# A change to a kernel

A Trainium2 kernel in Tile for eight cores. Each change is traced through the code before it is run; then its result is given, and at the end why.

## The inputs

From the reference program:

~~~python
kernel_name = 'mk_macaron_d1_jaxref_r8_591c04'
~~~

The reference program's inputs, by name, type and shape, before any split over the cores:

~~~text
L0_attn_x: bfloat16 [4, 512, 128]
L0_attn_Wa: bfloat16 [128, 16]
L0_attn_ba: bfloat16 [16]
L0_attn_We: bfloat16 [128, 16]
L0_attn_be: bfloat16 [16]
L0_attn_Wi: bfloat16 [128, 128]
L0_attn_Wo: bfloat16 [128, 128]
L0_attn_Wv: bfloat16 [128, 128]
L0_attn_Wout: bfloat16 [128, 128]
L0_attn_chi: bfloat16 [16]
L0_attn_beta_p: bfloat16 [16]
L0_attn_iv_p: bfloat16 [16]
L0_attn_ov_p: bfloat16 [16]
L0_ffn_gate_w: bfloat16 [128, 8]
L0_ffn_Wg: bfloat16 [8, 128, 256]
L0_ffn_Wu: bfloat16 [8, 128, 256]
L0_ffn_Wd: bfloat16 [8, 256, 128]
~~~

## The kernel

This version passes the check below. Lines that stand in the diff are not repeated here, as marked.

~~~python
# ... lines 1 to 3 stand in the diff
from concourse import mybir
from concourse.libnrt import (
    PhysicalAddress,
    get_dma_mask_from_physical,
    logical_to_physical_core_id,
    TRN2_NUM_CORES_PER_NODE as NODE,
)
BF = mybir.dt.bfloat16
F16 = mybir.dt.float16
F32 = mybir.dt.float32
# ... lines 14 to 24 stand in the diff
    c32[:, :128] = np.eye(128)
    for r in range(N_ROUNDS):
        step = float(FAN) ** -(r + 1)
        c32[:, 128 + r] = -(p % 16 + 1) * step
        c32[p, 136 + 8 * r + p // 16] = step
    c16 = np.zeros((128, 4, 128), np.float16)
    c16[:, 0] = np.eye(128)
    c16[:, 1] = (p[:, None] // 16 == p[None, :] // 16)
    for g in range(4):
        c16[p, 3, 16 * g + 4 * g + p // 32] = 1.0
    for j in p:
        c16[j, 2, j ^ 4] = -1.0 if j % 8 < 4 else 1.0
    return c32, c16
def kernel(tc, ins, outs):
    nc = tc.nc
    out = outs[0]
    V, S, T, G = nc.vector, nc.scalar, nc.tensor, nc.gpsimd
    ET = mybir.EngineType
    def route(arm, rank):
        node = arm.logical - arm.logical % 8
        pd = logical_to_physical_core_id((node + rank) % NODE, arm.node_id_4, trn_type="TRN2")
        pa = PhysicalAddress.from_phys(pd, node_id=arm.node_id_4)
        return pa, get_dma_mask_from_physical(arm.pa.phys, pd)
    def peer_send(cc, dst, src, sem):
        n = None
        for arm in tc.SwitchCoreId([ET.Pool], n=4 * NODE):
            pa, mask = route(arm, arm.logical % 8 ^ 1)
            k = bin(mask).count("1")
            assert n in (None, k)
            n = k
            cc.remote_dma(dst, src, remote_sem=sem, pid=pa.pnc, routing_id=pa.rid, dma_engine_mask=mask)
        cc.wait_inc(sem, n, acquire=[dst])
# ... lines 57 to 62 stand in the diff
        tc.sbuf_pool(name="rot", bufs=3) as rp,
        tc.psum_pool(name="psA", bufs=2) as pA,
        tc.psum_pool(name="psB", bufs=1) as pB,
        tc.psum_pool(name="psM", bufs=2) as pM,
# ... lines 67 to 90 stand in the diff
        nc.sync.dma_start(out=wqk[:, 1], in_=ins["L0_attn_Wo"][:, :])
        wv = cp.tile([128, 160], BF, name="wv")
        nc.sync.dma_start(out=wv[:, 0:128], in_=ins["L0_attn_Wv"][:, :])
        nc.sync.dma_start(out=wv[:, 128:144], in_=ins["L0_attn_We"][:, :])
        nc.sync.dma_start(out=wv[:, 144:160], in_=ins["L0_attn_Wa"][:, :])
        wo = cp.tile([128, 128], BF, name="wo")
        nc.sync.dma_start(out=wo[:], in_=ins["L0_attn_Wout"][:, :])
        brow = cp.tile([1, 160], BF, name="brow")
# ... lines 99 to 110 stand in the diff
        gw = cp.tile([128, 8], F32, name="gw")
        onesrow = cp.tile([1, 128], BF, name="onesrow")
        G.memset(onesrow[:], 1.0)
        eps = cp.tile([128, 1], F32, name="eps")
        G.memset(eps[:], 1e-5)
        wqkz = cp.tile([128, 2, 16, 32], BF, name="wqkz")
        G.memset(wqkz[:], 0.0)
# ... lines 118 to 200 stand in the diff
                cnt = wp.tile([128, N_ROUNDS], F32, name="cnt" + nm)
                ind = wp.tile([128, N_ROUNDS], F32, name="ind" + nm)
                ind16 = wp.tile([128, N_ROUNDS], F16, name="ind16" + nm)
                junk = wp.tile([128, 512], BF, name="junk" + nm)
# ... lines 205 to 214 stand in the diff
                tb = pM.tile([128, 512], F32, name="m", tag="m")
                def update(r):
                    last = r + 1 == N_ROUNDS
                    if not last:
                        V.tensor_scalar(out=ind16[:, r : r + 1], in0=cnt[:, r : r + 1], scalar1=-257.0, scalar2=None, op0=ALU.is_ge)
                        jp = pM.tile([128, 512], F32, name="m", tag="m")
                        T.matmul(jp[:, 0:1], lhsT=blk, rhs=ind16[:, r : r + 1], start=True, stop=True)
                    V.tensor_scalar(out=ind[:, r : r + 1], in0=cnt[:, r : r + 1], scalar1=-257.0, scalar2=None, op0=ALU.is_ge)
                    T.matmul(tb[:, 0:8], lhsT=ind[:, r : r + 1].to_broadcast([128, 128]),
                             rhs=c32[:, 136 + 8 * r : 144 + 8 * r], start=(r == 0), stop=last)
                    if not last:
                        step = -(float(FAN) ** -(r + 1))
                        V.scalar_tensor_tensor(out=thr[:, r + 1 : r + 2], in0=jp[:, 0:1], scalar=step,
                                               in1=bas[:, r : r + 1], op0=ALU.mult, op1=ALU.add)
                        V.scalar_tensor_tensor(out=lo[:, r + 1 : r + 2], in0=jp[:, 0:1], scalar=step,
                                               in1=lo[:, r : r + 1], op0=ALU.mult, op1=ALU.add)
                        if r + 2 < N_ROUNDS:
                            V.tensor_tensor(out=bas[:, r + 1 : r + 2], in0=lo[:, r + 1 : r + 2], in1=njv(r + 2), op=ALU.add)
# ... lines 233 to 328 stand in the diff
                pv = ps[:, 0 : 2 * n].rearrange("p (t n) -> p t n", n=n)
                for t in range(2):
                    T.matmul(pv[:, t], lhsT=src[:, t * 128 : (t + 1) * 128], rhs=wv[:, 0:n], start=True, stop=False)
                    T.matmul(pv[:, t], lhsT=onesrow[:], rhs=brow[:, 0:n], start=False, stop=True)
                ez = wp.tile([128, 2, n - 128], F32, name=f"ez{i}")
                S.activation(out=ez[:], in_=pv[:, :, 128:n], func=AF.Exp, scale=-1.0)
                V.tensor_scalar(out=ez[:], in0=ez[:], scalar1=1.0, scalar2=None, op0=ALU.add)
                ex = wp.tile([128, 2, 16], F32, name=f"ex{i}")
                V.reciprocal(ex[:], ez[:, :, 0:16])
                for t in range(2):
                    V.tensor_tensor(out=va[i][:, t, :, 0:8],
                                    in0=pv[:, t, 0:128].rearrange("p (h d) -> p h d", d=8),
                                    in1=ex[:, t].unsqueeze(2).to_broadcast([128, 16, 8]), op=ALU.mult)
# ... lines 342 to 349 stand in the diff
            def scores(u):
                i, pr = units[u]
                sps[u] = sp = pA.tile([128, 2, 2, 256], F32, name="a", tag="a")
                for kt in range(2):
                    for z in range(2):
                        hd = 2 * pr + z
                        g, r = hd // 4, hd % 4
                        rows = slice(32 * r, 32 * r + 32)
                        T.matmul(sp[:, z, kt], lhsT=kT[i][rows, g, kt * 128 : (kt + 1) * 128], rhs=qT[rows, g],
                                 start=True, stop=True, tile_position=(32 * r, 0))
            def attend(u):
                i, pr = units[u]
                pe = rp.tile([128, 2, 2, 256], BF, name="pe")
                S.activation(out=pe[:], in_=sps[u][:], func=AF.Exp, scale=float(1.0 / np.sqrt(8.0)))
                return pe
            def weigh(u, pe):
                i, pr = units[u]
                for z in range(2):
                    hd = 2 * pr + z
                    for kt in range(2):
                        for qt in range(2):
                            T.matmul(av[:, qt, hd, 0:10], lhsT=pe[:, z, kt, qt * 128 : (qt + 1) * 128],
                                     rhs=va[i][:, kt, hd], start=(u == 0 and z == kt == qt == 0), stop=True,
                                     skip_group_check=True)
            sq = wp.tile([128, 3, 4, 256], F16, name="sq")
            nm = wp.tile([16, 3], F32, name="nm")
            bad = wp.tile([16, 1], F32, name="bad")
            badi = wp.tile([1, 1], mybir.dt.int32, name="badi")
            def norms(k, src):
                V.tensor_tensor(out=sq[:, k], in0=src[:], in1=src[:], op=ALU.mult)
                ps = pM.tile([128, 512], F32, name="m", tag="m")
                for g in range(4):
                    T.matmul(ps[0:16, 0:256], lhsT=c16[:, 3, 16 * g : 16 * g + 16], rhs=sq[:, k, g],
                             start=(g == 0), stop=(g == 3))
                V.tensor_reduce(out=nm[:, k : k + 1], in_=ps[0:16, 0:256], op=ALU.max, axis=AX)
            def range_flag():
                V.tensor_tensor(out=nm[:, 1:2], in0=nm[:, 1:2], in1=nm[:, 2:3], op=ALU.max)
                V.tensor_tensor(out=nm[:, 0:1], in0=nm[:, 0:1], in1=nm[:, 1:2], op=ALU.mult)
# ... lines 388 to 394 stand in the diff
                sc = float(1.0 / np.sqrt(8.0))
                for hd in range(16):
                    g, r = hd // 4, hd % 4
                    rows = slice(32 * r, 32 * r + 32)
                    for qt in range(2):
                        sp = pA.tile([128, 2, 256], F32, name="s2", tag="a")
                        for i in range(2):
                            T.matmul(sp[:, i], lhsT=qT[rows, g, qt * 128 : (qt + 1) * 128], rhs=kT[i][rows, g],
                                     start=True, stop=True, tile_position=(32 * r, 0))
                        mx = rp.tile([128, 1], F32, name="mx")
                        V.tensor_reduce(out=mx[:], in_=sp[:], op=ALU.max, axis=mybir.AxisListType.XY, negate=True)
                        V.tensor_scalar(out=mx[:], in0=mx[:], scalar1=sc, scalar2=None, op0=ALU.mult)
                        pq = rp.tile([128, 2, 256], F16, name="pq")
                        S.activation(out=pq[:], in_=sp[:], func=AF.Exp, scale=sc, bias=mx[:])
                        tp = pM.tile([128, 4, 128], F16, name="m2", tag="m")
                        for k in range(4):
                            T.transpose(tp[:, k], pq[:, k // 2, (k % 2) * 128 : (k % 2) * 128 + 128], id16)
                        pk = rp.tile([128, 4, 128], F16, name="pk")
                        V.tensor_copy(pk[:], tp[:])
# ... lines 414 to 443 stand in the diff
            dn = wp.tile([128, 2, 16], F32, name="dn")
            V.tensor_tensor(out=dn[:], in0=apr[:], in1=av[:, :, :, 9], op=ALU.mult)
            V.tensor_tensor(out=dn[:], in0=dn[:], in1=av[:, :, :, 8], op=ALU.add)
            V.reciprocal(dn[:], dn[:])
            o = wp.tile([128, 2, 16, 8], F16, name="o")
            oTp = pM.tile([128, 256], F16, name="m2", tag="m")
            oT = wp.tile([128, 256], F16, name="oT")
            ao = pM.tile([128, 512], F32, name="m", tag="m")
            x2 = wp.tile([128, 2, 128], F32, name="x2")
            for t in range(2):
                V.tensor_tensor(out=o[:, t], in0=av[:, t, :, 0:8], in1=dn[:, t].unsqueeze(2).to_broadcast([128, 16, 8]),
                                op=ALU.mult)
                T.transpose(oTp[:, t * 128 : (t + 1) * 128], o[:, t].rearrange("p h d -> p (h d)"), id16)
            V.tensor_copy(oT[:], oTp[:])
# ... lines 458 to 464 stand in the diff
                                       op0=ALU.mult, op1=ALU.add)
            n_eng = 8
            for arm in tc.SwitchCoreId([ET.Pool], n=4 * NODE):
                me = arm.logical % 8
                if me == 0:
                    G.tensor_copy(gath[:, 0], xf[:])
                    cc.wait_inc(cc.sems[3], 7 * n_eng, acquire=[gath[:]])
                else:
                    pa, mask = route(arm, 0)
                    eng = [i for i in range(16) if mask >> i & 1][:n_eng]
                    assert len(eng) == n_eng
                    cc.remote_dma(gath[:, me], xf[:], remote_sem=cc.sems[3], pid=pa.pnc, routing_id=pa.rid,
                                  dma_engine_mask=sum(1 << i for i in eng))
        for q, eng in ((0, nc.sync), (1, nc.scalar)):
            eng.dma_start(
                out=out[2 * q : 2 * q + 2].rearrange("b (h p c) d -> p (b h) (c d)", h=2, c=2),
                in_=gath[:, 4 * q : 4 * q + 4],
            )
~~~

## The check

Each version is built for the chip and then run in the instruction-level simulator with its race detector on. The run must end, and the outputs must be finite and agree with the reference within bounds. A version can fail by a data race, a semaphore race, a deadlock, NaN or inf, wrong values, a read of memory that it has not written, or a refusal by the build. The simulator fills memory that was never written with NaN and refuses most reads of bytes that still belong to an earlier tile. Tile gives a tile its slot at its first write; tiles of one tag take their slots in the order in which the code first writes them, while other ready work may be reordered; a deadlock over slots is found when the kernel is built.

## Change 1, to the kernel above

~~~diff
--- before.py
+++ after.py
@@ -1,3 +1,4 @@
+import ml_dtypes
 import numpy as np
 import concourse.bass as bass
 import concourse.tile as tile
@@ -14,11 +15,12 @@
 ALU = mybir.AluOpType
 AF = mybir.ActivationFunctionType
 AX = mybir.AxisListType.X
+BF_NP = ml_dtypes.bfloat16
 N_ROUNDS = 5
 FAN = 17
 SAFE = 64.0
 def input_shard_spec():
-    return {"L0_attn_x": (("core_a", "core_b"), "hbm", None)}
+    return {"L0_attn_x": (("core_a", "core_b"), None, None)}
 def _consts():
     p = np.arange(128)
     c32 = np.zeros((128, 128 + 8 + 8 * N_ROUNDS), np.float32)
@@ -57,6 +59,7 @@
     c32_np, c16_np = _consts()
     c32_d = nc.inline_tensor(c32_np, name="c32")
     c16_d = nc.inline_tensor(c16_np, name="c16")
+    idb_d = nc.inline_tensor(np.eye(128).astype(BF_NP), name="idb")
     with (
         tc.sbuf_pool(name="const", bufs=1) as cp,
         tc.sbuf_pool(name="work", bufs=1) as wp,
@@ -67,24 +70,35 @@
     ):
         wrm = cp.tile([128, 512], BF, name="wrm")
         V.memset(wrm[:], 0.0)
-        S.preload_act_table_set("natural_log_exp_and_others")
-        xb = cp.tile([128, 2, 128], BF, name="xb")
-        nc.sync.dma_start(out=xb[:], in_=ins["L0_attn_x"][0].rearrange("(p c) d -> p c d", c=2))
+        xb = cp.tile([128, 4, 128], BF, name="xb")
+        for arm in tc.SwitchCoreId([ET.SP], n=4 * NODE):
+            for k in range(2):
+                hf = arm.logical % 2 ^ k
+                nc.sync.dma_start(
+                    out=xb[:, 2 * k : 2 * k + 2],
+                    in_=ins["L0_attn_x"][0, 256 * hf : 256 * hf + 256].rearrange("(p c) d -> p c d", c=2))
+        idb = cp.tile([128, 128], BF, name="idb")
+        nc.scalar.dma_start(out=idb[:], in_=idb_d[:, :])
+        gwb = cp.tile([128, 8], BF, name="gwb")
+        nc.scalar.dma_start(out=gwb[:], in_=ins["L0_ffn_gate_w"][:, :])
         c32 = cp.tile([128, 136 + 8 * N_ROUNDS], F32, name="c32s")
         nc.scalar.dma_start(out=c32[:], in_=c32_d[:, :])
-        gwb = cp.tile([128, 8], BF, name="gwb")
-        nc.sync.dma_start(out=gwb[:], in_=ins["L0_ffn_gate_w"][:, :])
+        c16 = cp.tile([128, 4, 128], F16, name="c16s")
+        nc.scalar.dma_start(out=c16[:], in_=c16_d[:, :, :])
+        S.preload_act_table_set("natural_log_exp_and_others")
         wg = cp.tile([128, 8, 256], BF, name="wg")
         wu = cp.tile([128, 8, 256], BF, name="wu")
         wd = cp.tile([128, 8, 2, 128], BF, name="wd")
-        c16 = cp.tile([128, 4, 128], F16, name="c16s")
         def load_experts(q):
             es = slice(4 * q, 4 * q + 4)
             nc.sync.dma_start(out=wg[:, es], in_=ins["L0_ffn_Wg"][es].rearrange("e d i -> d e i"))
             nc.sync.dma_start(out=wu[:, es], in_=ins["L0_ffn_Wu"][es].rearrange("e d i -> d e i"))
             nc.sync.dma_start(out=wd[:, es], in_=ins["L0_ffn_Wd"][es].rearrange("e (p h) d -> p e h d", h=2))
         load_experts(0)
-        nc.sync.dma_start(out=c16[:], in_=c16_d[:, :, :])
+        prm = cp.tile([128, 4], BF, name="prm")
+        for i, nm in enumerate(["L0_attn_beta_p", "L0_attn_iv_p", "L0_attn_ov_p", "L0_attn_chi"]):
+            src = ins[nm][:].unsqueeze(1).unsqueeze(2).to_broadcast([16, 8, 1])
+            nc.sync.dma_start(out=prm[:, i : i + 1], in_=src)
         load_experts(1)
         wqk = cp.tile([128, 2, 128], BF, name="wqk")
         nc.sync.dma_start(out=wqk[:, 0], in_=ins["L0_attn_Wi"][:, :])
@@ -99,12 +113,8 @@
         G.memset(brow[:], 0.0)
         nc.sync.dma_start(out=brow[:, 128:144], in_=ins["L0_attn_be"][:].unsqueeze(0))
         nc.sync.dma_start(out=brow[:, 144:160], in_=ins["L0_attn_ba"][:].unsqueeze(0))
-        prm = cp.tile([128, 4], BF, name="prm")
-        for i, nm in enumerate(["L0_attn_beta_p", "L0_attn_iv_p", "L0_attn_ov_p", "L0_attn_chi"]):
-            src = ins[nm][:].unsqueeze(1).unsqueeze(2).to_broadcast([16, 8, 1])
-            nc.sync.dma_start(out=prm[:, i : i + 1], in_=src)
         id32 = c32[:, 0:128]
-        ones32 = cp.tile([16, 1], F32, name="ones32")
+        ones32 = cp.tile([128, 128], F32, name="ones32")
         G.memset(ones32[:], 1.0)
         id16 = c16[:, 0]
         blk = c16[:, 1]
@@ -118,83 +128,119 @@
         va = [wp.tile([128, 2, 16, 10], F16, name=f"va{i}") for i in range(2)]
         for i in range(2):
             G.memset(va[i][:, :, :, 9:10], 1.0)
-        affo = [wp.tile([128, 2, 8], F32, name=f"affo{i}") for i in range(2)]
+        affo = wp.tile([128, 2, 8], F32, name="affo")
         xTo = wp.tile([128, 256], F16, name="xTo")
         gath = wp.tile([128, 8, 256], BF, name="gath")
         V.memzero(gath[:])
         with tc.collective(
             replica_groups=[list(range(8))],
-            shared_outs=[affo[0][:], affo[1][:], xTo[:], gath[:]],
+            shared_outs=[affo[:], xTo[:], gath[:]],
             sems=4,
         ) as cc, tc.manual_schedule(engines={ET.PE, ET.Activation, ET.DVE, ET.Pool}):
             wps = pM.tile([128, 512], F32, name="m", tag="m")
-            for _ in range(12):
+            for _ in range(4):
                 T.matmul(wps[:], lhsT=wrm[:, 0:128], rhs=wrm[:], start=True, stop=True)
-            def layernorm_T(x, nm, want32):
-                st = wp.tile([128, 2, 6], F32, name="st" + nm)
-                mv = wp.tile([128, 2, 2], F32, name="mv" + nm)
-                rs = wp.tile([128, 2], F32, name="rs" + nm)
-                for t in range(2):
+            def rstd(rs, mv):
+                S.activation(out=rs, in_=mv, func=AF.Ln, bias=eps[:])
+                S.activation(out=rs, in_=rs, func=AF.Exp, scale=-0.5)
+            def center_gate():
+                V.tensor_copy(gw[:], gwb[:])
+                ps = pM.tile([128, 512], F32, name="m", tag="m")
+                T.matmul(ps[:, 0:8], lhsT=ones32[:], rhs=gw[:], start=True, stop=True)
+                V.scalar_tensor_tensor(out=gw[:], in0=ps[:, 0:8], scalar=-1.0 / 128, in1=gw[:], op0=ALU.mult, op1=ALU.add)
+            def ffn(x, nt, idx, nm, tail):
+                full = nt == 4
+                st = wp.tile([128, nt, 6], F32, name="st" + nm)
+                mv = wp.tile([128, nt, 2], F32, name="mv" + nm)
+                rs = wp.tile([128, nt], F32, name="rs" + nm)
+                x32 = wp.tile([128, nt, 128], F32, name="x32" + nm)
+                raw = pM.tile([128, nt, 128], x.dtype, name="m", tag="m")
+                for t in range(nt):
+                    T.transpose(raw[:, t], x[:, t], idx)
+                for t in range(nt):
                     V.bn_stats(st[:, t], x[:, t])
-                for t in range(2):
+                for t in range(nt):
                     V.bn_aggr(mv[:, t], st[:, t])
-                S.activation(out=rs[:], in_=mv[:, :, 1], func=AF.Ln, bias=eps[:])
-                S.activation(out=rs[:], in_=rs[:], func=AF.Exp, scale=-0.5)
-                xn = wp.tile([128, 2, 128], F32, name="xn" + nm)
-                ps = pM.tile([128, 512], F32, name="m", tag="m")
-                for t in range(2):
-                    V.tensor_scalar(out=xn[:, t], in0=x[:, t], scalar1=mv[:, t, 0:1], scalar2=rs[:, t : t + 1],
-                                    op0=ALU.subtract, op1=ALU.mult)
-                    T.transpose(ps[:, t * 128 : (t + 1) * 128], xn[:, t], id32)
-                x32 = None
-                if want32:
-                    x32 = wp.tile([128, 256], F32, name="x32" + nm)
-                    S.copy(x32[:], ps[:, 0:256])
-                x16 = wp.tile([128, 256], F16, name="x16" + nm)
-                V.tensor_copy(x16[:], ps[:, 0:256])
-                return x16, x32
-            def ffn(x, nm, ao, sem, after_silu):
-                x16, x32 = layernorm_T(x, nm, True)
+                if full:
+                    center_gate()
+                S.copy(x32[:], raw[:])
+                rstd(rs[:], mv[:, :, 1])
                 lg = pM.tile([128, 512], F32, name="m", tag="m")
-                for t in range(2):
-                    T.matmul(lg[:, 8 * t : 8 * t + 8], lhsT=x32[:, t * 128 : (t + 1) * 128], rhs=gw[:],
-                             start=True, stop=True)
-                mx = wp.tile([128, 2], F32, name="mx" + nm)
-                lgv = lg[:, 0:16].rearrange("p (t e) -> p t e", e=8)
-                V.tensor_reduce(out=mx[:], in_=lgv, op=ALU.max, axis=AX, negate=True)
-                aff = wp.tile([128, 2, 8], F32, name="aff" + nm)
-                den = wp.tile([128, 2], F32, name="den" + nm)
-                for t in range(2):
-                    S.activation(out=aff[:, t], in_=lgv[:, t], func=AF.Exp, bias=mx[:, t : t + 1])
+                lgv = lg[:, 0 : 8 * nt].rearrange("p (t e) -> p t e", e=8)
+                for t in range(nt):
+                    T.matmul(lgv[:, t], lhsT=x32[:, t], rhs=gw[:], start=True, stop=True)
+                mx = wp.tile([128, nt], F32, name="mx" + nm)
+                z = wp.tile([128, nt, 8], F32, name="z" + nm)
+                aff = wp.tile([128, nt, 8], F32, name="aff" + nm)
+                den = wp.tile([128, nt], F32, name="den" + nm)
+                bc = lambda a: a.unsqueeze(2).to_broadcast([128, nt, 8])
+                V.tensor_reduce(out=mx[:], in_=lgv, op=ALU.max, axis=AX)
+                V.tensor_tensor(out=z[:], in0=lgv, in1=bc(mx[:]), op=ALU.subtract)
+                V.tensor_tensor(out=z[:], in0=z[:], in1=bc(rs[:]), op=ALU.mult)
+                S.activation(out=aff[:], in_=z[:], func=AF.Exp)
+                if full:
+                    sigmoids()
                 S.preload_act_table(AF.Silu)
+                xn = wp.tile([128, 2, 128], F16, name="xn" + nm)
+                xps = pM.tile([128, 2, 128], F16, name="m", tag="m")
+                V.tensor_scalar(out=xn[:, 0], in0=x[:, 0], scalar1=mv[:, 0, 0:1], scalar2=rs[:, 0:1],
+                                op0=ALU.subtract, op1=ALU.mult)
+                T.transpose(xps[:, 0], xn[:, 0], id16)
                 V.tensor_reduce(out=den[:], in_=aff[:], op=ALU.add, axis=AX)
                 V.reciprocal(den[:], den[:])
-                V.tensor_tensor(out=aff[:], in0=aff[:], in1=den[:].unsqueeze(2).to_broadcast([128, 2, 8]), op=ALU.mult)
-                peer_send(cc, ao[:], aff[:], sem)
                 rep = wp.tile([128, 4, 8, 16], F32, name="rep" + nm)
-                V.tensor_copy(rep[:, 0:2], aff[:].unsqueeze(3).to_broadcast([128, 2, 8, 16]))
-                y = wp.tile([128, 2, 128, 8], F16, name="y" + nm)
+                if full:
+                    V.tensor_tensor(out=rep[:], in0=aff[:].unsqueeze(3).to_broadcast([128, 4, 8, 16]),
+                                    in1=den[:].unsqueeze(2).unsqueeze(3).to_broadcast([128, 4, 8, 16]), op=ALU.mult)
+                    V.tensor_tensor(out=aff[:], in0=aff[:], in1=bc(den[:]), op=ALU.mult)
+                else:
+                    V.tensor_tensor(out=aff[:], in0=aff[:], in1=bc(den[:]), op=ALU.mult)
+                    V.tensor_copy(rep[:, 0:2], aff[:].unsqueeze(3).to_broadcast([128, 2, 8, 16]))
+                at = pB.tile([128, 4, 128], F32, name="at", tag="at")
+                def aff_T(t):
+                    T.transpose(at[:, t], rep[:, t].rearrange("p e j -> p (e j)"), id32)
+                if not full:
+                    peer_send(cc, affo[:], aff[:], cc.sems[2])
+                V.tensor_scalar(out=xn[:, 1], in0=x[:, 1], scalar1=mv[:, 1, 0:1], scalar2=rs[:, 1:2],
+                                op0=ALU.subtract, op1=ALU.mult)
+                T.transpose(xps[:, 1], xn[:, 1], id16)
+                for t in range(nt):
+                    aff_T(t)
+                x16 = wp.tile([128, 2, 128], F16, name="x16" + nm)
+                V.tensor_copy(x16[:], xps[:])
+                y = wp.tile([128, 2, 128, 4], F16, name="y" + nm)
+                yw = wp.tile([128, 2, 128, 8], F16, name="yw" + nm)
                 gus, yps, hs, sls = {}, {}, {}, {}
                 def pe_gu(e):
+                    if e > 7:
+                        return
                     gus[e] = gu = pA.tile([128, 2, 2, 256], F32, name="a", tag="a")
                     for k, w in enumerate((wg, wu)):
                         for hf in range(2):
-                            T.matmul(gu[:, k, hf], lhsT=w[:, e, hf::2], rhs=x16[:], start=True, stop=True)
+                            T.matmul(gu[:, k, hf], lhsT=w[:, e, hf::2], rhs=x16[:].rearrange("p t n -> p (t n)"),
+                                     start=True, stop=True)
                 def silu(e):
+                    if e > 7:
+                        return
                     sls[e] = rp.tile([128, 2, 256], F16, name="sl")
                     S.activation(out=sls[e][:], in_=gus[e][:, 0], func=AF.Silu)
-                def mul_h(e):
+                def back(e):
                     hs[e] = rp.tile([128, 2, 256], F16, name="h")
                     V.tensor_tensor(out=hs[e][:], in0=sls[e][:], in1=gus[e][:, 1], op=ALU.mult)
-                def pe_y(e):
                     if e % 2 == 0:
                         yps[e // 2] = pB.tile([128, 2, 2, 128], F32, name="yp", tag="y")
                     for t in range(2):
                         for hf in range(2):
                             T.matmul(yps[e // 2][:, e % 2, t], lhsT=hs[e][:, hf, t * 128 : (t + 1) * 128], rhs=wd[:, e, hf],
                                      start=(hf == 0), stop=(hf == 1))
+                    pe_gu(e + 2)
                 def y_out(q):
                     S.copy(y[:, :, :, 2 * q : 2 * q + 2].rearrange("p t d e -> p e t d"), yps[q][:])
+                def y_weigh(q):
+                    for t in range(2):
+                        V.tensor_tensor(out=yw[:, t, :, 2 * q : 2 * q + 2].rearrange("p d e -> p e d"), in0=yps[q][:, :, t],
+                                        in1=w16[:, t, 2 * q : 2 * q + 2].unsqueeze(2).to_broadcast([128, 2, 128]),
+                                        op=ALU.mult)
                 lo = wp.tile([128, N_ROUNDS], F32, name="lo" + nm)
                 thr = wp.tile([128, N_ROUNDS], F32, name="thr" + nm)
                 bas = wp.tile([128, N_ROUNDS], F32, name="bas" + nm)
@@ -205,10 +251,6 @@
                 G.memset(lo[:, 0:1], 0.0)
                 njv = lambda r: c32[:, 128 + r : 129 + r]
                 G.tensor_tensor(out=bas[:, 0:1], in0=lo[:, 0:1], in1=njv(1), op=ALU.add)
-                at = pB.tile([128, 512], F32, name="at", tag="at")
-                def rep_T(k):
-                    for t in (2 * k, 2 * k + 1):
-                        T.transpose(at[:, t * 128 : (t + 1) * 128], rep[:, t].rearrange("p e j -> p (e j)"), id32)
                 def count(r):
                     th = njv(0) if r == 0 else thr[:, r : r + 1]
                     S.activation(out=junk[:], in_=at[:], func=AF.Sign, bias=th, accum_out=cnt[:, r : r + 1])
@@ -233,96 +275,103 @@
                 w = wp.tile([128, 2, 8], F32, name="w" + nm)
                 w16 = wp.tile([128, 2, 8], F16, name="w16" + nm)
                 def weights():
-                    V.tensor_tensor(out=w[:], in0=aff[:], in1=tb[:, 0:8].unsqueeze(1).to_broadcast([128, 2, 8]), op=ALU.is_ge)
-                    V.tensor_tensor(out=w16[:], in0=w[:], in1=aff[:], op=ALU.mult)
+                    V.tensor_tensor(out=w[:], in0=aff[:, 0:2], in1=tb[:, 0:8].unsqueeze(1).to_broadcast([128, 2, 8]), op=ALU.is_ge)
+                    V.tensor_tensor(out=w16[:], in0=w[:], in1=aff[:, 0:2], op=ALU.mult)
                 pe_gu(0)
-                rep_T(0)
                 pe_gu(1)
                 silu(0)
-                mul_h(0)
-                V.tensor_copy(rep[:, 2:4], ao[:].unsqueeze(3).to_broadcast([128, 2, 8, 16]))
-                silu(1)
-                rep_T(1)
-                pe_y(0)
-                pe_gu(2)
+                k = 0
+                if not full:
+                    back(0)
+                    silu(1)
+                    back(1)
+                    silu(2)
+                    k = 2
+                    V.tensor_copy(rep[:, 2:4], affo[:].unsqueeze(3).to_broadcast([128, 2, 8, 16]))
+                    for t in range(2):
+                        aff_T(2 + t)
+                    y_out(0)
                 count(0)
-                mul_h(1)
                 for r in range(N_ROUNDS - 1):
-                    silu(r + 2)
                     update(r)
-                    pe_y(r + 1)
-                    if r + 3 < 8:
-                        pe_gu(r + 3)
-                    if r % 2 == 0:
-                        y_out(r // 2)
+                    silu(k + 1)
                     count(r + 1)
-                    mul_h(r + 2)
-                silu(6)
-                update(4)
+                    back(k)
+                    if k % 2 == 1 and k < 4:
+                        y_out(k // 2)
+                    k += 1
+                update(N_ROUNDS - 1)
                 weights()
-                pe_y(5)
-                y_out(2)
-                pe_gu(7)
-                mul_h(6)
-                silu(7)
-                mul_h(7)
-                after_silu()
-                yw = wp.tile([128, 2, 128, 8], F16, name="yw" + nm)
-                for t in range(2):
-                    V.tensor_tensor(out=yw[:, t, :, 0:6], in0=y[:, t, :, 0:6],
-                                    in1=w16[:, t, 0:6].unsqueeze(1).to_broadcast([128, 128, 6]), op=ALU.mult)
-                pe_y(6)
-                pe_y(7)
+                if k == 6:
+                    y_weigh(2)
+                while k < 8:
+                    silu(k + 1)
+                    back(k)
+                    if k % 2 == 1:
+                        y_weigh(k // 2)
+                    k += 1
+                    if k == 7:
+                        tail()
+                        for t in range(2):
+                            V.tensor_tensor(out=yw[:, t, :, 0:4], in0=y[:, t],
+                                            in1=w16[:, t, 0:4].unsqueeze(1).to_broadcast([128, 128, 4]), op=ALU.mult)
                 acc = pM.tile([128, 2, 128], F32, name="m", tag="m")
                 for t in range(2):
-                    V.tensor_tensor(out=yw[:, t, :, 6:8].rearrange("p d e -> p e d"), in0=yps[3][:, :, t],
-                                    in1=w16[:, t, 6:8].unsqueeze(2).to_broadcast([128, 2, 128]), op=ALU.mult)
                     for e in range(8):
                         T.matmul(acc[:, t], lhsT=id16, rhs=yw[:, t, :, e], start=(e == 0), stop=(e == 7))
                 return acc
-            def fold_wout():
-                sg = cp.tile([128, 4], F32, name="sgp")
+            sg = cp.tile([128, 4], F32, name="sgp")
+            gain = cp.tile([128, 1], F32, name="gain")
+            ang = cp.tile([128, 2], F32, name="ang")
+            cs = cp.tile([128, 2], F32, name="cs")
+            rot = cp.tile([128, 2, 128], F16, name="rotm")
+            def sigmoids():
                 S.activation(out=sg[:, 0:3], in_=prm[:, 0:3], func=AF.Exp, scale=-1.0)
                 S.activation(out=sg[:, 3:4], in_=prm[:, 3:4], func=AF.Exp, scale=-2.0)
-                G.tensor_scalar(out=sg[:], in0=sg[:], scalar1=1.0, scalar2=None, op0=ALU.add)
+            def rotation():
+                V.tensor_scalar(out=sg[:], in0=sg[:], scalar1=1.0, scalar2=None, op0=ALU.add)
                 V.reciprocal(sg[:], sg[:])
-                gain = cp.tile([128, 1], F32, name="gain")
-                ang = cp.tile([128, 2], F32, name="ang")
                 G.tensor_scalar(out=ang[:, 0:1], in0=sg[:, 0:1], scalar1=-float(np.pi), scalar2=float(np.pi / 2),
                                 op0=ALU.mult, op1=ALU.add)
                 G.tensor_scalar(out=ang[:, 1:2], in0=sg[:, 0:1], scalar1=float(np.pi), scalar2=None, op0=ALU.mult)
+                S.activation(out=cs[:], in_=ang[:], func=AF.Sin)
+                S.preload_act_table_set("natural_log_exp_and_others")
                 G.tensor_scalar(out=sg[:, 3:4], in0=sg[:, 3:4], scalar1=2.0, scalar2=-1.0, op0=ALU.mult, op1=ALU.add)
                 G.tensor_mul(gain[:], sg[:, 1:2], sg[:, 2:3])
                 G.tensor_mul(gain[:], gain[:], sg[:, 3:4])
-                cs = cp.tile([128, 2], F32, name="cs")
-                S.activation(out=cs[:], in_=ang[:], func=AF.Sin)
-                S.preload_act_table_set("natural_log_exp_and_others")
                 G.tensor_scalar(out=cs[:], in0=cs[:], scalar1=gain[:], scalar2=None, op0=ALU.mult)
-                rot = cp.tile([128, 2, 128], F16, name="rotm")
                 G.tensor_scalar(out=rot[:, 0], in0=c16[:, 2], scalar1=cs[:, 1:2], scalar2=None, op0=ALU.mult)
                 G.tensor_scalar(out=rot[:, 1], in0=id16, scalar1=cs[:, 0:1], scalar2=None, op0=ALU.mult)
-                return rot
-            xr = wp.tile([128, 2, 128], F32, name="x0")
-            V.tensor_copy(xr[:], xb[:])
-            V.tensor_copy(gw[:], gwb[:])
             G.tensor_copy(wqkz[:, :, :, 0:8], wqk[:].rearrange("p a (h i) -> p a h i", i=8))
-            rots = []
-            acc = ffn(xr, "f1", affo[0], cc.sems[0], lambda: rots.append(fold_wout()))
+            acc = ffn(xb, 4, idb[:], "f1", rotation)
             x1 = wp.tile([128, 2, 128], F32, name="x1")
+            st = wp.tile([128, 2, 6], F32, name="sta")
+            mv = wp.tile([128, 2, 2], F32, name="mva")
+            rs = wp.tile([128, 2], F32, name="rsa")
+            xn = wp.tile([128, 2, 128], F16, name="xna")
+            xTt = wp.tile([128, 2, 128], F16, name="xTt")
+            xT = xTt[:].rearrange("p t n -> p (t n)")
+            xps = pM.tile([128, 2, 128], F16, name="m", tag="m")
             for t in range(2):
-                V.scalar_tensor_tensor(out=x1[:, t], in0=acc[:, t], scalar=0.5, in1=xr[:, t], op0=ALU.mult, op1=ALU.add)
-            xT, _ = layernorm_T(x1, "at", False)
-            peer_send(cc, xTo[:], xT[:], cc.sems[1])
+                V.scalar_tensor_tensor(out=x1[:, t], in0=acc[:, t], scalar=0.5, in1=xb[:, t], op0=ALU.mult, op1=ALU.add)
+                V.bn_stats(st[:, t], x1[:, t])
+                V.bn_aggr(mv[:, t], st[:, t])
+                rstd(rs[:, t : t + 1], mv[:, t, 1:2])
+            for t in range(2):
+                V.tensor_scalar(out=xn[:, t], in0=x1[:, t], scalar1=mv[:, t, 0:1], scalar2=rs[:, t : t + 1],
+                                op0=ALU.subtract, op1=ALU.mult)
+                T.transpose(xps[:, t], xn[:, t], id16)
+            V.tensor_copy(xTt[:], xps[:])
+            peer_send(cc, xTo[:], xT, cc.sems[1])
             qT = wp.tile([128, 4, 256], F16, name="qT")
             kT = [wp.tile([128, 4, 256], F16, name=f"kT{i}") for i in range(2)]
             apr = wp.tile([128, 2, 16], F32, name="apr")
-            def project(dst, which, src, cpy):
-                ps = pA.tile([128, 4, 256], F32, name="a", tag="a")
-                for g in range(4):
-                    T.matmul(ps[:, g], lhsT=wqkz[:, which, 4 * g : 4 * g + 4].rearrange("p h i -> p (h i)"), rhs=src,
-                             start=True, stop=True)
-                for g in (0, 2):
-                    cpy(dst[:, g : g + 2], ps[:, g : g + 2])
+            def project(dst, which, src, half, cpy):
+                ps = pA.tile([128, 2, 256], F32, name="a", tag="a")
+                for g in range(2):
+                    T.matmul(ps[:, g], lhsT=wqkz[:, which, 4 * (2 * half + g) : 4 * (2 * half + g) + 4].rearrange("p h i -> p (h i)"),
+                             rhs=src, start=True, stop=True)
+                cpy(dst[:, 2 * half : 2 * half + 2], ps[:])
             def values(i, src):
                 n = 160 if i == 0 else 144
                 ps = pM.tile([128, 512], F32, name="m", tag="m")
@@ -342,8 +391,8 @@
                 G.tensor_copy(va[i][:, :, :, 8], ex[:])
                 if i == 0:
                     G.tensor_scalar(out=apr[:], in0=ez[:, :, 16:32], scalar1=1e-8, scalar2=None, op0=ALU.mult)
-            project(qT, 0, xT[:], V.tensor_copy)
-            project(kT[0], 1, xT[:], S.copy)
+            project(qT, 0, xT, 0, V.tensor_copy)
+            project(kT[0], 1, xT, 0, S.copy)
             av = pB.tile([128, 2, 16, 16], F32, name="av", tag="y")
             units = [(i, pr) for i in range(2) for pr in range(8)]
             sps = {}
@@ -388,7 +437,7 @@
                 V.tensor_scalar(out=bad[:], in0=nm[:, 0:1], scalar1=8.0 * SAFE * SAFE, scalar2=None, op0=ALU.is_le)
                 V.tensor_scalar(out=bad[:], in0=bad[:], scalar1=-1.0, scalar2=1.0, op0=ALU.mult, op1=ALU.add)
                 ps = pM.tile([128, 512], F32, name="m", tag="m")
-                T.matmul(ps[0:1, 0:1], lhsT=bad[:], rhs=ones32[:],
+                T.matmul(ps[0:1, 0:1], lhsT=bad[:], rhs=ones32[0:16, 0:1],
                          start=True, stop=True)
                 V.tensor_copy(badi[:], ps[0:1, 0:1])
             def attend_with_max(av):
@@ -414,30 +463,41 @@
                         for k in range(4):
                             T.matmul(av[:, qt, hd, 0:10], lhsT=pk[:, k], rhs=va[k // 2][:, k % 2, hd],
                                      start=(hd == qt == k == 0), stop=True, skip_group_check=True)
+            def fold_wout():
+                V.tensor_tensor(out=rot[:, 0], in0=rot[:, 0], in1=rot[:, 1], op=ALU.add)
+                wop = pM.tile([128, 512], F32, name="m", tag="m")
+                T.matmul(wop[:, 0:128], lhsT=rot[:, 0], rhs=wo[:], start=True, stop=True)
+                V.tensor_copy(woutp[:], wop[:, 0:128])
+            woutp = cp.tile([128, 128], F16, name="woutp")
             scores(0)
+            project(qT, 0, xT, 1, V.tensor_copy)
+            project(kT[0], 1, xT, 1, V.tensor_copy)
             values(0, xT)
-            norms(0, qT)
-            norms(1, kT[0])
-            scores(1)
-            pend = None
             for u in range(16):
                 pe = attend(u)
-                if u == 1:
-                    project(kT[1], 1, xTo[:], V.tensor_copy)
+                if u == 0:
+                    scores(1)
+                    scores(2)
+                if u == 2:
+                    project(kT[1], 1, xTo[:], 0, V.tensor_copy)
+                if u == 3:
+                    project(kT[1], 1, xTo[:], 1, V.tensor_copy)
+                if u == 4:
                     values(1, xTo)
-                if u == 2:
+                if u + 3 < 16 and u > 0:
+                    pass
+                if 0 < u < 14:
+                    scores(u + 2)
+                weigh(u, pe)
+                if u == 6:
+                    norms(0, qT)
+                if u == 7:
+                    norms(1, kT[0])
+                if u == 8:
                     norms(2, kT[1])
                     range_flag()
-                if u + 2 < 16:
-                    scores(u + 2)
-                weigh(u, pe)
-                if u == 4:
-                    rot = rots[0]
-                    V.tensor_tensor(out=rot[:, 0], in0=rot[:, 0], in1=rot[:, 1], op=ALU.add)
-                    wop = pM.tile([128, 512], F32, name="m", tag="m")
-                    T.matmul(wop[:, 0:128], lhsT=rot[:, 0], rhs=wo[:], start=True, stop=True)
-                    woutp = cp.tile([128, 128], F16, name="woutp")
-                    V.tensor_copy(woutp[:], wop[:, 0:128])
+                if u == 9:
+                    fold_wout()
             flag = nc.values_load(badi[:], engines=[ET.PE, ET.Activation, ET.DVE], min_val=0, max_val=16)
             with tc.If(flag > 0, preferred_fallthrough_block=False):
                 attend_with_max(av)
@@ -458,7 +518,7 @@
             for t in range(2):
                 T.matmul(ao[:, t * 128 : (t + 1) * 128], lhsT=oT[:, t * 128 : (t + 1) * 128], rhs=woutp[:], start=True, stop=True)
                 V.tensor_tensor(out=x2[:, t], in0=ao[:, t * 128 : (t + 1) * 128], in1=x1[:, t], op=ALU.add)
-            acc = ffn(x2, "f2", affo[1], cc.sems[2], lambda: None)
+            acc = ffn(x2, 2, id32, "f2", lambda: None)
             xf = wp.tile([128, 256], BF, name="xf")
             for t in range(2):
                 V.scalar_tensor_tensor(out=xf[:, t * 128 : (t + 1) * 128], in0=acc[:, t], scalar=0.5, in1=x2[:, t],
~~~

### Trace

1. Hunks in the diff's order.
- Header and spec: `ml_dtypes` import, `BF_NP`, and `L0_attn_x` no longer split over "hbm".
- Constants and loads: `idb_d`/`idb`; `xb` grows to [128,4,128], loaded in a `SwitchCoreId([ET.SP])`; `c16`, `prm`, `gwb` loads move; `ones32` becomes [128,128].
- Collective: `affo` becomes a single tile; sems[0] loses its user.
- ffn: `raw`, `center_gate`, `lg`, `xps`, `jp`, `tb`, `acc` on pM tag "m" (2 slots); `at` is [128,4,128]; `y` has 4 experts; the expert loop is re-pipelined with tags "a" (2) and "y" (1).
- Rotation split into `sigmoids`/`rotation`/`fold_wout`.
- Attention: inline layernorm, `project` by halves, new unit order.
- Tail: second ffn called with `nt` = 2.

2. Input halves. `hf = arm.logical % 2 ^ k` parses as `(logical % 2) ^ k`. An even core puts rows 0..255 in `xb[:, 0:2]` and 256..511 in `xb[:, 2:4]`; an odd core does the reverse. Does the output agree? `gath[:, me]` goes to `(b h)`, so h = me % 2, which is the own half. Every arm writes all four blocks, and `xb` is read only after the switch. Values agree.

3. Gate algebra. `x32` now holds the raw transpose, not normalised data. `center_gate` forms column sums of `gw` through the all-ones matmul and subtracts sum/128. Then x·(gw − mean) = (x − mean)·gw, and `z` multiplies by `rs` after subtracting the max. `rs` is positive, so the max is the same one. Is `gw` centred twice? `if full:` runs it only in the first ffn, and the second reuses it. Tokens sit on partitions in `lg` and in `rs`, so the broadcast is right.

4. Operands. The `raw` tile has dtype `x.dtype`: BF in the first call with `idb`, F32 in the second with `id32`. The Trainium skill's PSUM page says transposes write the input dtype uncast, which fits. `S.copy` from bf16 PSUM is a legal read. Each V op takes at most one PSUM tensor: `z` has `lgv`, `y_weigh` has `yps[q]`, x1 has `acc`. Several start=True matmuls in the `lg` bank write disjoint columns and none continues a group, so cleared bits do no harm. `idb`, `c16`, `gwb` and `prm` are all loaded before the collective.

5. Tag "m", first ffn, by first write: `wps`, `raw`, gate `ps`, `lg`, `xps`, jp0, `tb`, jp1, jp2, jp3, `acc`.
- `raw` in B, `ps` in A once `wps` is done.
- `lg` in B after `S.copy(x32[:], raw[:])`; `xps` in A after `gw` is written.
- jp0 in B after `z` has read `lg`; `tb` in A after `V.tensor_copy(x16[:], xps[:])`.
- jp1..jp3 share B, each freed by the `thr`/`lo` ops. `acc` follows jp3.

Each release is issued on its engine before the waiter needs it. In ACT order, `S.copy(x32...)` needs only `raw`. In the second ffn the preceding tiles are `oTp` and `ao`; `raw` follows `oTp`, and `lg` follows `ao`, read into `x2`. No cycle.

6. Expert loop, full, k from 0. `pe_gu(0)`, `pe_gu(1)`, `silu(0)`, `count(0)`.
- r=0: `silu(1)`, `back(0)`, whose `pe_gu(2)` takes gus[0]'s slot after both readers.
- r=1: `silu(2)`, `back(1)`, `y_out(0)`. r=2: `back(2)` opens yps[1] after `y_out(0)`.
- r=3: `back(3)`, `y_out(1)`, k=4. Then `update(4)`, `weights()`.
- k=4, 5: `back(4)`, `back(5)`, `y_weigh(2)`. k=6: `back(6)` opens yps[3]; k becomes 7, `tail()` runs, and `yw` 0:4 is written from `y`. k=7: `back(7)`, `y_weigh(3)`.

All eight `yw` columns exist before `acc`. Every `silu(k+1)` has its `gus`.

7. Expert loop, partial. `back(0)`, `back(1)`, `silu(2)`, k=2; `y_out(0)` precedes `back(2)`. r=1 gives `y_out(1)`; r=3 ends at k=6 with yps[2] held. `if k == 6: y_weigh(2)` comes after `weights()` and before `back(6)`, the only new taker of tag "y". Its inputs come from `back(4)`, `back(5)` and `weights()`, all issued earlier. No cycle.

8. Affinities. In full, `rep` takes `aff`·`den` before `aff` is overwritten by the same product, so threshold and comparison see equal values. In partial, `at` blocks 2 and 3 come from `affo` after the sems[2] wait on Pool. `affo` receives one remote write in the kernel and has no earlier reader. Both peers send before waiting. xTo uses sems[1], gath sems[3]; each semaphore has one phase.

9. Count shape: `in_=at[:]` is now [128,4,128] while `junk` is still [128,512]. Is this refused? Both name 512 contiguous fp32 or bf16 elements per partition in the same order, so the machine sees equal counts and `accum_out` sums the same values. The Trainium skill does not say whether the builder compares ranks. This stays as a risk, not a finding.

10. Tag "a" around `scores(0)`: q half 0, k half 0, sp0, q half 1, k half 1. While sp0 waits for `attend(0)`, can k half 1 start? If it had to follow sp0, PE would stall before `values(0)`, whose Exp precedes `attend(0)` on ACT: a cycle. Slots come from a free pool, and q half 1 is freed by its V copy. The long-lived `tb` beside jp1..jp3 in step 5 needs that same behaviour. It closes on `project(qT, 0, xT, 1, V.tensor_copy)`, which is on DVE and depends on nothing later.

11. Attention units. u=0: `attend(0)` frees sp0; scores 1 and 2 fill both slots. u=1: `scores(3)` after `attend(1)`. u=2: the kT[1] half 0 projection uses the slot of sps[2], then `scores(4)` after its copy. u=3: half 1, `scores(5)`. u=13: `scores(15)`. Unit 8 scores are issued at u=6, after both kT[1] halves; va[1] is written at u=4, before `weigh(8)`. `scores(0)` needs only g=0, in half 0. norms run at u=6..8, after all halves.

12. Rotation. `sg` is filled by `sigmoids` before Silu is preloaded; Sin runs after `silu(7)`, then `preload_act_table_set("natural_log_exp_and_others")` precedes the next Ln and Exp. `rot` is complete long before `fold_wout` at u=9; `woutp` is read after the loop. `ones32[0:16, 0:1]` matches `bad`.

13. PSUM totals: tag "a" 2×4 KiB, "m" 2×2, "at" 2, "y" 2, together 16 KiB, eight banks. SBUF growth is small, and `y` shrinks.

14. Weighing. No ordering, value or initialisation fault remains. The riskiest new access is k half 1 on tag "a", closed by the V copy of q half 1. What remains open is the rank mismatch of `at` and `junk` and the first write of `xb` inside a switch, both builder questions. The forecast is a pass.

Verdict before the run: it passes the check (chance of passing: 70 in 100).

### Result

The version passed the check.

## Why change 1 passed

A near version read memory that it had not written, or went out of bounds:

~~~text
concourse.bass_interp.WorkerFailure: Worker process crashed during simulation: 5 (exit code 1), 6 (exit code 1)
Worker 5 raised RuntimeError: Attempt to read data for sbuf tensor ywf2_3531 (id: 220) accessed memory that's uninitialized
(The other workers' errors are in this exception's `raised`, and on stderr.)
~~~

From that version to this one:

~~~diff
--- before.py
+++ after.py
@@ -300,9 +300,9 @@
                     if k % 2 == 1 and k < 4:
                         y_out(k // 2)
-                    if k == 5:
-                        late = True
                     k += 1
                 update(N_ROUNDS - 1)
                 weights()
+                if k == 6:
+                    y_weigh(2)
                 while k < 8:
                     silu(k + 1)
~~~

The easiest place to break is the hand-over of expert pairs to `yw`. The four rounds before the last `update` call `back` on k = 0..3 in the first `ffn`, but on k = 2..5 in the second, which starts at `k = 2`. Pairs 0 and 1 go through `y_out`. Pair 2 is complete after `back(5)`.

In the first `ffn`, k = 5 falls in the `while` loop, whose `if k % 2 == 1` calls `y_weigh(2)`. In the second, k = 5 falls in the round loop, where `k < 4` excludes `y_out`; the `while` then runs only k = 6 and 7 and weighs pair 3. Only `if k == 6: y_weigh(2)` writes columns 4:6 of the second `yw`. It stands after `weights()`, which supplies `w16`, and before `back(6)`.

The near version has no such call; it only sets `late = True` at k = 5 in the round loop, which writes nothing to `yw`. Its message names `ywf2_3531`, the buffer of the call with `"f2"`, and not `ywf1`. The message names no instruction, but in the code only the `acc` matmuls, with `rhs=yw[:, t, :, e]`, read `yw`, and e = 4 is the first of them to touch columns 4:6. The rule, a refused read of unwritten bytes, comes from the simulator and the message; the coverage count comes from the code.

On a chip. No chip run of this version is shown, and a pass in the simulator leaves that open.

The trace in hindsight. The forecast was right. Step 7 decided it: the second call "ends at k=6 with yps[2] held", and it cites `if k == 6: y_weigh(2)`. It tested slot order there; "All eight `yw` columns exist" was concluded in step 6 for the first call only.

Step 8 is false in "after the sems[2] wait on Pool". Its "Both peers send before waiting" holds in effect, since each send needs only that core's own `aff` and stands behind no wait for the peer's send on sems[2]. `cc.wait_inc` here, without `block_collective=True`, executes nothing on Pool; the copy reading `affo` waits, through `acquire=[dst]`.

Recounted and right: 16 KiB of PSUM, unit 8 scores at u = 6, both expert loops. The pass settles the doubts about `at` against `junk` and about `xb` written inside a switch. Step 10 rested on slots coming from a free pool.

To carry over. When one software-pipelined loop serves two calls with different starting indices, list for each call which statement writes every column the final reduction reads, especially the pair completed as one loop hands over to the next.
